# A change to a kernel

A Trainium2 kernel in raw Bass. Each change is traced through the code before it is run; then its result is given, and at the end why.

## The inputs

From the reference program:

~~~python
kernel_name = 'mk_gnn_resnorm_d4_gnn_r32_1eed57'
~~~

The reference program's inputs, by name, type and shape:

~~~text
x: float32 [50000, 128]
src: int32 [100000]
dst: int32 [100000]
L0_gnn_W1: float32 [128, 256]
L0_gnn_b1: float32 [256]
L0_gnn_W2: float32 [256, 128]
L0_gnn_b2: float32 [128]
L1_gnn_ws0: float32 [128, 256]
L1_gnn_wn0: float32 [128, 256]
L1_gnn_b0: float32 [256]
L1_gnn_ws1: float32 [256, 256]
L1_gnn_wn1: float32 [256, 256]
L1_gnn_b1: float32 [256]
L1_gnn_ws2: float32 [256, 128]
L1_gnn_wn2: float32 [256, 128]
L1_gnn_b2: float32 [128]
L2_gnn_W_msg: float32 [128, 128]
L2_gnn_b_msg: float32 [128]
L2_gnn_W_att: float32 [256, 1]
L2_gnn_b_att: float32 [1]
L2_gnn_W_ih: float32 [384, 128]
L2_gnn_b_ih: float32 [384]
L2_gnn_W_hh: float32 [384, 128]
L2_gnn_b_hh: float32 [384]
L2_gnn_gamma: float32 [128]
L2_gnn_beta: float32 [128]
L3_gnn_W_neigh: float32 [128, 128]
L3_gnn_b_neigh: float32 [128]
L3_gnn_W_self: float32 [128, 128]
L3_gnn_b_self: float32 [128]
~~~

## The kernel

This version passes the check below. Parts that the changes do not touch are left out, as marked.

~~~python
import math
from contextlib import ExitStack
import concourse.bass as bass
from concourse import mybir
F32 = mybir.dt.float32
F32R = mybir.dt.float32r
BF16 = mybir.dt.bfloat16
I32 = mybir.dt.int32
U32 = mybir.dt.uint32
ALU = mybir.AluOpType
ACT = mybir.ActivationFunctionType
AX_X = mybir.AxisListType.X
P = 128
D = 128
HID = 256
NODES = 50000
EDGES = 100000
BLK = 4
# ... lines 19 to 42 left out
AHEAD = 11
# ... lines 44 to 49 left out
KEEP = 4
# ... lines 51 to 127 left out
def build_program(nc, x, src, dst, w1, b1, w2, b2, ws0, wn0, sb0, ws1, wn1, sb1, ws2, wn2, sb2,
# ... lines 129 to 139 left out
    t_h = dram("t_h", (2 * NPAD, HID))
# ... lines 141 to 150 left out
    sums_by_width = {w: dram(f"sums_{w}", (NPAD + 2 * P, w)) for w in (D, MW, HID)}
# ... lines 152 to 174 left out
    w1_s = sb("w1_s", [P, HID])
# ... lines 176 to 178 left out
    ws0_s = sb("ws0_s", [P, HID])
    wn0_s = sb("wn0_s", [P, HID])
    sb0_r = sb("sb0_r", [P, 2, HID])
    ws1_s = sb("ws1_s", [P, 2, HID])
    wn1_s = sb("wn1_s", [P, 2, HID])
    sb1_c = sb("sb1_c", [P, 2])
    wuv_s = sb("wuv_s", [P, 2, HID])
# ... lines 186 to 199 left out
    bank = [top.enter_context(nc.psum_tensor(f"bank{i}", [P, 512], F32)) for i in range(8)]
# ... lines 201 to 211 left out
        def sem(self, name):
            self.own_sems.append(nc.alloc_semaphore(f"{self.name}_{name}"))
            return self.own_sems[-1]
        def sems(self, name, n=2):
            return [self.sem(f"{name}{u}") for u in range(n)]
    def weight_loads():
# ... lines 218 to 221 left out
        loads = [
# ... lines 223 to 226 left out
            (wuv_s[:, :, 0:D], ws2.rearrange("(k p) f -> p k f", p=P)),
            (wuv_s[:, :, D:HID], wn2.rearrange("(k p) f -> p k f", p=P)),
# ... lines 229 to 238 left out
        for k in range(2):
            loads += [(sb0_r[:, k, :], row(sb0, HID)), (bm_r[:, k, 0:D], row(b_msg, D)),
                      (bm_r[:, k, D:D + 1], row(b_att, 1))]
        return loads
    def sort_and_scale():
        with ExitStack() as ctx:
# ... lines 245 to 278 left out
            xin = [tmp(f"x{u}", [P, GRP]) for u in range(AHEAD)]
            made, padded, got, weighted = sem("made"), sem("padded"), sem("got"), sem("weights")
            chain, cast, marked = sem("chain"), sem("cast"), sem("marked")
            turned, kept, zeroed = sem("turned"), sem("kept"), sem("zeroed")
# ... lines 283 to 319 left out
            def _(sp):
                def load_rows(t):
                    if t == T - 1:
                        sp.dma_start(xin[t % AHEAD][0:LASTP, :],
                                     x[(T - 1) * GRP:NODES, :].rearrange("(p b) f -> p (b f)", b=BLK))\
                          .then_inc(loaded[t % AHEAD], 16)
                    else:
                        sp.dma_start(xin[t % AHEAD][:, :], group_of(x[0:(T - 1) * GRP, :], t))\
# ... lines 328 to 344 left out
                for t in range(T):
                    sp.wait_ge(scaled, t + 1)
                    sp.dma_start(group_of(t_x0[0:NPAD, :], t), xin[t % AHEAD][:, :])\
# ... lines 348 to 358 left out
            def _(pe):
                pe.wait_ge(made, MADE)
                for n in range(4):
                    pe.matmul(bank[4 + n][:, :], zeros[:, 0:P], zeros[:, :], start=True, stop=False,
                              skip_group_check=True)
# ... lines 364 to 371 left out
                pe.wait_ge(kept, 4)
                for n in range(2):
                    pe.matmul(bank[2 + n][:, :], zeros[:, 0:P], zeros[:, :], start=True, stop=False,
                              skip_group_check=True)
                pe.wait_ge(parted, 1)
                pe.matmul(bank[0][:, 0:COLS], ones[:, :], part[:, :], start=True, stop=True).then_inc(started, 1)
                def shift_piece(i):
                    pe.wait_ge(cummed, i + 1)
                    a, b = PIECES[i]
                    pe.matmul(bank[1][:, a:b], below[:, :], cum[:, a + 1:b + 1, BLK - 1], start=True, stop=False,
                              skip_group_check=True)
                    pe.matmul(bank[1][:, a:b], corner[:, :], cum[:, a:b, BLK - 1], start=False, stop=True,
                              skip_group_check=True).then_inc(shifted, 1)
                for n in range(ROUNDS):
# ... lines 386 to 388 left out
                    for c0 in range(n * PACK, min(n * PACK + PACK, EC)):
                        to, off = max(first_slot(c0), 0), first_slot(c0)
                        while to < min(off + OFFS, SLOTS):
                            upto = min(off + OFFS, SLOTS, (to // P + 1) * P)
                            last = pe.matmul(
# ... lines 394 to 397 left out
                                start=False, stop=False, skip_group_check=True)
                            to = upto
                        to, off = max(first_cell(c0), 0), first_cell(c0)
                        while to < min(off + CELLS, T * BLK):
                            upto = min(off + CELLS, T * BLK, (to // 256 + 1) * 256)
                            last = pe.matmul(
# ... lines 404 to 406 left out
                                start=False, stop=False, skip_group_check=True)
# ... lines 408 to 420 left out
            def _(act):
                act.wait_ge(turned, 1)
                act.activation(s_t[:, LEAD:LEAD + 512], bank[0][:, :], ACT.Copy).then_inc(kept, 1)
                act.activation(s_t[:, LEAD + 512:CW], bank[1][:, 0:CW - LEAD - 512], ACT.Copy).then_inc(kept, 1)
# ... lines 425 to 429 left out
                for t in range(T):
# ... lines 431 to 434 left out
                    for b in range(BLK):
                        f = slice(b * D, (b + 1) * D)
                        last = act.activation(xin[t % AHEAD][:, f], xin[t % AHEAD][:, f], ACT.Copy,
# ... lines 438 to 443 left out
            def _(dve):
# ... lines 445 to 483 left out
                dve.tensor_copy(d_t[:, LEAD:LEAD + 512], bank[2][:, :]).then_inc(kept, 1)
# ... lines 485 to 501 left out
                dve.tensor_tensor(above[:, :], d[:, :], bound[:, :], ALU.is_ge).then_inc(kept, 1)
                dve.wait_ge(kept, 4)
# ... lines 504 to 676 left out
    class EdgeRows:
        def __init__(self, ph, table, width, split=False):
# ... lines 679 to 723 left out
        def take_hi(self, act, q):
# ... lines 725 to 727 left out
            act.activation(self.hi[:, a:b, :], self.rows[:, a:b, :], ACT.Copy).then_inc(self.split, 1)
# ... lines 729 to 751 left out
        def sum_by_feature(self, pe, q, banks, close=True):
            todo = pieces(q.r, not (isinstance(q.t, int) and q.t >= T // SG * SG))
            for h, to in enumerate(banks):
                for i, (k, a, b, off) in enumerate(todo):
                    sources = ((self.hi, k), (self.lo, k)) if self.halves else ((self.rows, self.ring(q) + k),)
                    for s, (part, at) in enumerate(sources):
                        last = pe.matmul(to[:, a:b], part[:, at, h * P:(h + 1) * P],
                                         self.onehot[:, k, off:off + b - a], start=(i + s == 0),
                                         stop=(close and i + 1 == len(todo) and s + 1 == len(sources)),
                                         skip_group_check=True)
# ... lines 762 to 875 left out
    def kept_slab(kept, q):
        return kept[:, bass.ds(q.use(KEEP) * GRP, GRP)]
# ... lines 878 to 914 left out
    def general_sums(table, width, kind="rows"):
        JUNK = NPAD + P
        sums = sums_by_width[width]
        with ExitStack() as ctx:
# ... lines 919 to 936 left out
            parted, added, copied = ph.sem("parted"), ph.sem("added"), ph.sem("copied")
# ... lines 938 to 941 left out
            def _(sp):
# ... lines 943 to 958 left out
                sp.wait_ge(added, 16 * EC)
# ... lines 960 to 973 left out
            def _(pool):
# ... lines 975 to 984 left out
                with pool.Fori(0, EC) as c:
# ... lines 986 to 997 left out
                    pool.indirect_dma_start(
                        out=sums, out_offset=bass.IndirectOffsetOnAxis(ap=to_now[:, :], axis=0),
                        in_=part[:, :], in_offset=None, compute_op=ALU.add).then_inc(added, 16)
# ... lines 1001 to 1017 left out
            def _(dve):
# ... lines 1019 to 1027 left out
                with dve.Fori(0, EC) as c:
# ... lines 1029 to 1033 left out
                    dve.wait_ge(added, c * 16)
# ... lines 1035 to 1059 left out
    def scale_degrees():
        with ExitStack() as ctx:
# ... lines 1062 to 1067 left out
            turned, kept, link = ph.sem("turned"), ph.sem("kept"), ph.sem("link")
            block = ctx.enter_context(nc.Block())
            @block.sync
            def _(sp):
                sp.dma_start(deg[:, :], deg_d).then_inc(got, 16)
                sp.wait_ge(made, 2)
                sp.dma_start(dinv_d, root[:, :]).then_inc(kept, 16)
                sp.dma_start(inv_d, b[:, :]).then_inc(kept, 16)
                sp.wait_ge(kept, 32)
# ... lines 1077 to 1112 left out
    def scale_x():
        with ExitStack() as ctx:
            ph = Phase(ctx, "sx")
            xin, xout = ph.pair("in", [P, GRP], n=4), ph.pair("out", [P, GRP], n=4)
# ... lines 1117 to 1119 left out
            def _(sp):
                over_groups(sp, [(0, lambda q: load_x(sp, q, xin, loaded, scaled)),
# ... lines 1122 to 1125 left out
            def _(act):
                def scale(q):
# ... lines 1128 to 1130 left out
                    for b in range(BLK):
                        last = act.activation(xout[q.r][:, b * D:(b + 1) * D], xin[q.r][:, b * D:(b + 1) * D],
                                              ACT.Copy, scale=col(dinv_n, q.t * BLK + b))
# ... lines 1134 to 1143 left out
    def gcn_first():
        with ExitStack() as ctx:
            ph = Phase(ctx, "g1")
            e = EdgeRows(ph, t_x0, D, split=True)
            own_rows, xin = ph.pair("own", [P, GRP]), ph.pair("x", [P, GRP])
            scale_row = ph.pair("scale", [P, GRP])
            agg = ph.pair("agg", [P, GRP])
            hid = ph.pair("hid", [P, 2, GRP])
            hout, rout = ph.pair("hout", [P, GRP]), ph.pair("rout", [P, GRP])
# ... lines 1153 to 1161 left out
            def _(sp):
                over_groups(sp, [
                    (0, lambda q: load(sp, q, own_rows[q.u][:, :], own_group(t_x0, q.t), loaded[q.u], e.summed)),
                    (1, lambda q: load(sp, q, scale_row[q.u][:, :], row_of(dinv_d, q.t), loaded_s[q.u], agged)),
                    (6, lambda q: load_x(sp, q, xin, loaded_x, rested)),
                    (7, lambda q: store(sp, q, group_of(t_h0[0:NPAD, :], q.t), hout[q.u][:, :], scaled, st_h)),
                    (8, lambda q: store(sp, q, group_of(r1, q.t), rout[q.u][:, :], rested, st_r))])
                all_stored(sp, st_h, st_r)
            @block.tensor
            def _(pe):
                def sums(q):
# ... lines 1173 to 1177 left out
                    for b in range(BLK):
                        last = pe.matmul(nodes(bank[q.u])[:, b, :], own_rows[q.u][:, b * D:(b + 1) * D],
                                         id_own1[:, :], start=False, stop=(b == BLK - 1),
                                         skip_group_check=True)
# ... lines 1182 to 1190 left out
                def down(q):
# ... lines 1192 to 1194 left out
                    for b in range(BLK):
                        for h in range(2):
                            last = pe.matmul(bank[4 + q.u][:, b * D:(b + 1) * D],
                                             hid[q.u][:, h, b * P:(b + 1) * P], w2_s[:, h, :],
                                             start=(h == 0), stop=(h == 1), skip_group_check=True)
# ... lines 1200 to 1202 left out
            def _(act):
                def relu(q):
# ... lines 1205 to 1207 left out
                    for h in range(2):
                        last = act.activation(hid[q.u][:, h, :], bank[2 + 4 * q.u + h][:, :], ACT.Relu,
                                              bias=b1_c[:, h:h + 1])
                    last.then_inc(relued, 1)
                def scale(q):
# ... lines 1213 to 1216 left out
                    for b in range(BLK):
                        last = act.activation(hout[q.u][:, b * D:(b + 1) * D],
                                              bank[4 + q.u][:, b * D:(b + 1) * D], ACT.Copy,
# ... lines 1220 to 1223 left out
            def _(dve):
# ... lines 1225 to 1231 left out
                def rest(q):
# ... lines 1233 to 1236 left out
                    for b in range(BLK):
                        f = slice(b * D, (b + 1) * D)
                        last = dve.scalar_tensor_tensor(out=rout[q.u][:, f], in0=hout[q.u][:, f],
                                                        scalar=col(dinv2_n, q.t * BLK + b),
                                                        in1=xin[q.u][:, f], op0=ALU.mult, op1=ALU.add)
                    last.then_inc(link, 1)
                    dve.wait_ge(link, q.t + 1)
                    dve.tensor_tensor(rout[q.u][:, :], rout[q.u][:, :],
# ... lines 1245 to 1247 left out
    def gcn_second():
        with ExitStack() as ctx:
# ... lines 1250 to 1255 left out
            loaded, added, stored = ph.sems("loaded", 4), ph.sem("added"), ph.sems("stored", 4)
# ... lines 1257 to 1263 left out
            def _(sp):
                over_groups(sp, [
                    (3, lambda q: load(sp, q, rest[q.r][:, :], group_of(r1, q.t), loaded[q.r], added, 4)),
# ... lines 1267 to 1295 left out
            def _(act):
                def hold(q):
# ... lines 1298 to 1300 left out
                    act.activation(planes(agg[q.u]), nodes(bank[q.u]), ACT.Copy).then_inc(held, 1)
                def weight(q):
                    act.wait_ge(turned, q.t + 1)
                    if not is_first(q.t):
                        act.wait_ge(added, q.t - 1)
                    for b in range(BLK):
                        last = act.activation(scaled[q.u][:, b * D:(b + 1) * D],
                                              bank[2 + q.u][:, b * D:(b + 1) * D], ACT.Copy,
# ... lines 1309 to 1315 left out
                def catch(q):
# ... lines 1317 to 1319 left out
                    act.activation(xt[q.u][:, :], bank[4 + q.u][:, :], ACT.Copy).then_inc(caught, 1)
                over_groups(act, [(7, catch), (2, hold), (4, lambda q: ln.root(act, q)), (3, weight), (5, apply)])
            @block.vector
            def _(dve):
                def add(q):
# ... lines 1325 to 1328 left out
                    dve.tensor_tensor(z[q.r][:, :], scaled[q.u][:, :], rest[q.r][:, :], ALU.add)\
                       .then_inc(added, 1)
                    dve.wait_ge(added, q.t + 1)
                    ln.take_stats(dve, q, z[q.r])
                e.on_vector(dve, [(0, lambda q: e.prepare(dve, q)), (4, lambda q: ln.invert(dve, q)), (3, add)])
    def sage_first():
        with ExitStack() as ctx:
# ... lines 1336 to 1341 left out
            pre, hout = ph.pair("pre", [P, BLK * HID]), ph.pair("hout", [P, BLK * HID], n=4)
# ... lines 1343 to 1356 left out
                                        caught, st_t))])
                all_stored(sp, stored, st_t)
            @block.tensor
            def _(pe):
                def sums(q):
                    e.fetched(pe, q)
                    if not is_first(q.t):
                        pe.wait_ge(agged, q.t - 1)
                    e.sum_by_feature(pe, q, [bank[q.u]]).then_inc(e.summed, 1)
                def dense(q):
                    pe.wait_ge(agged, q.t + 1)
                    if not is_first(q.t):
                        pe.wait_ge(biased, q.t - 1)
                    for b in range(BLK):
                        to = bank[4 + 2 * q.u + b // 2][:, (b % 2) * HID:(b % 2 + 1) * HID]
                        pe.matmul(to, xt[q.r][:, b * P:(b + 1) * P], ws0_s[:, :], start=True, stop=False,
                                  skip_group_check=True)
                        last = pe.matmul(to, agg[q.u][:, b * P:(b + 1) * P], wn0_s[:, :], start=False,
                                         stop=True, skip_group_check=True)
                    last.then_inc(hidden, 1)
                def cross(q):
                    pe.wait_ge(relued, q.t + 1)
                    if not (isinstance(q.t, int) and q.t < 1):
                        pe.wait_ge(caught, q.t)
                    for h in range(2):
                        for b in range(BLK):
                            last = pe.transpose(bank[2 + h][:, b * P:(b + 1) * P],
                                                hout[q.r][:, b * HID + h * P:b * HID + (h + 1) * P], ident[:, :])
                    last.then_inc(crossed, 1)
                over_groups(pe, [(1, sums), (3, dense), (6, cross)])
            @block.scalar
            def _(act):
                def relu(q):
                    act.wait_ge(biased, q.t + 1)
                    if not is_first(q.t, 4):
                        act.wait_ge(stored[q.r], q.m * 16)
                        act.wait_ge(crossed, q.t - 3)
                    act.activation(hout[q.r][:, :], pre[q.u][:, :], ACT.Relu).then_inc(relued, 1)
                def catch(q):
                    act.wait_ge(crossed, q.t + 1)
                    if not is_first(q.t):
                        act.wait_ge(st_t[q.u], q.n * 16)
                    for h in range(2):
                        last = act.activation(ht[q.u][:, h, :], bank[2 + h][:, :], ACT.Copy)
                    last.then_inc(caught, 1)
                over_groups(act, [(7, catch), (5, relu), (0, lambda q: e.take_hi(act, q))])
            @block.vector
            def _(dve):
                def mean(q):
                    dve.wait_ge(loaded[q.r], q.m * 16 + 16)
                    dve.wait_ge(e.summed, q.t + 1)
                    if not is_first(q.t):
                        dve.wait_ge(hidden, q.t - 1)
                    dve.scalar_tensor_tensor(out=planes(agg[q.u]), in0=planes(xt[q.r]), scalar=own[:, 0:1],
                                             in1=nodes(bank[q.u]), op0=ALU.mult, op1=ALU.add)\
                       .then_inc(link, 1)
                    dve.wait_ge(link, q.t + 1)
                    dve.wait_ge(loaded_s[q.u], q.n * 16 + 16)
                    dve.tensor_tensor(agg[q.u][:, :], agg[q.u][:, :], scale_row[q.u][:, :], ALU.mult)\
                       .then_inc(agged, 1)
                def bias(q):
                    dve.wait_ge(hidden, q.t + 1)
                    if not is_first(q.t):
                        dve.wait_ge(relued, q.t - 1)
                    for i in range(2):
                        last = dve.tensor_tensor(pre[q.u][:, i * 512:(i + 1) * 512], bank[4 + 2 * q.u + i][:, :],
                                                 sb0_r[:, :, :].rearrange("p b f -> p (b f)"), ALU.add)
                    last.then_inc(biased, 1)
                e.on_vector(dve, [(2, mean), (4, bias), (0, lambda q: e.prepare_split(dve, q))])
    def sage_second():
        with ExitStack() as ctx:
            ph = Phase(ctx, "s2")
            e = EdgeRows(ph, t_h, HID, split=True)
            scale_row = ph.pair("scale", [P, GRP])
            xin = ph.pair("x", [P, GRP])
            ht, agg = ph.pair("ht", [P, 2, GRP], n=4), ph.pair("agg", [P, 2, GRP])
            hid = ph.pair("hid", [P, 2, GRP])
            vout, rout = ph.pair("vout", [P, GRP]), ph.pair("rout", [P, GRP])
            loaded, loaded_s, loaded_x = ph.sems("loaded", 4), ph.sems("loaded_s"), ph.sems("loaded_x")
            agged, link, link2 = ph.sem("agged"), ph.sem("link"), ph.sem("link2")
# ... lines 1437 to 1443 stand in the diff
            @block.sync
            def _(sp):
                def loads(q):
                    load(sp, q, ht[q.r][:, :, :].rearrange("p h g -> p (h g)"), slab_of(htt, q.t), loaded[q.r],
                         hidden, 4)
                    load(sp, q, scale_row[q.u][:, :], row_of(inv_d, q.t), loaded_s[q.u], agged)
                over_groups(sp, [
                    (0, loads),
                    (2, lambda q: load(sp, q, xin[q.u][:, :], own_group(t_x1, q.t), loaded_x[q.u],
                                       rested)),
                    (3, lambda q: store(sp, q, group_of(t_v[0:NPAD, :], q.t), vout[q.u][:, :], kept, st_v)),
                    (3, lambda q: store(sp, q, group_of(r2, q.t), rout[q.u][:, :], rested, st_r))])
                all_stored(sp, st_v, st_r)
            @block.tensor
            def _(pe):
                def sums(q):
                    e.fetched(pe, q)
                    if not is_first(q.t):
                        pe.wait_ge(agged, q.t - 1)
                    e.sum_by_feature(pe, q, [bank[2 * q.u], bank[2 * q.u + 1]]).then_inc(e.summed, 1)
                def across(q):
                    pe.wait_ge(agged, q.t + 1)
                    if not (isinstance(q.t, int) and q.t < 1):
                        pe.wait_ge(relued, q.t)
                    for o in range(2):
                        for k, (w, r) in enumerate(((ws1_s, ht[q.r]), (wn1_s, agg[q.u]))):
                            for h in range(2):
                                last = pe.matmul(bank[4 + o][:, :], w[:, h, o * P:(o + 1) * P], r[:, h, :],
                                                 start=(k + h == 0), stop=(k + h == 2))
                    last.then_inc(hidden, 1)
                def down(q):
                    pe.wait_ge(relued, q.t + 1)
# ... lines 1476 to 1488 stand in the diff
            def _(act):
                def relu(q):
                    act.wait_ge(hidden, q.t + 1)
                    if not is_first(q.t):
                        act.wait_ge(lowered, q.t - 1)
                    for h in range(2):
                        last = act.activation(hid[q.u][:, h, :], bank[4 + h][:, :], ACT.Relu,
                                              bias=sb1_c[:, h:h + 1])
                    last.then_inc(relued, 1)
                def keep(q):
                    act.wait_ge(lowered, q.t + 1)
# ... lines 1500 to 1506 stand in the diff
                def mean(q):
                    dve.wait_ge(loaded[q.r], q.m * 16 + 16)
                    dve.wait_ge(e.summed, q.t + 1)
                    if not is_first(q.t):
                        dve.wait_ge(hidden, q.t - 1)
                    for h in range(2):
                        last = dve.scalar_tensor_tensor(out=planes(agg[q.u][:, h, :]), in0=planes(ht[q.r][:, h, :]),
                                                        scalar=own[:, 0:1], in1=nodes(bank[2 * q.u + h]),
                                                        op0=ALU.mult, op1=ALU.add)
                    last.then_inc(link, 1)
                    dve.wait_ge(link, q.t + 1)
                    dve.wait_ge(loaded_s[q.u], q.n * 16 + 16)
                    for h in range(2):
                        last = dve.tensor_tensor(agg[q.u][:, h, :], agg[q.u][:, h, :], scale_row[q.u][:, :],
                                                 ALU.mult)
                    last.then_inc(agged, 1)
                def rest(q):
                    dve.wait_ge(lowered, q.t + 1)
# ... lines 1525 to 1531 stand in the diff
                                      sb2_r[:, :, :].rearrange("p b f -> p (b f)"), ALU.add)\
                       .then_inc(link2, 1)
                    dve.wait_ge(link2, q.t + 1)
                    dve.wait_ge(kept, q.t + 1)
                    for b in range(BLK):
                        f = slice(b * D, (b + 1) * D)
                        last = dve.scalar_tensor_tensor(out=rout[q.u][:, f], in0=vout[q.u][:, f],
                                                        scalar=col(selfinv_n, q.t * BLK + b),
                                                        in1=rout[q.u][:, f], op0=ALU.mult, op1=ALU.add)
                    last.then_inc(rested, 1)
                e.on_vector(dve, [(0, lambda q: e.prepare_split(dve, q)), (1, mean), (3, rest)])
    def sage_third():
        with ExitStack() as ctx:
            ph = Phase(ctx, "s3")
            e = EdgeRows(ph, t_v, D)
            ln = LayerNorm(ph)
            rest, z, x2 = ph.pair("rest", [P, GRP]), ph.pair("z", [P, GRP], n=4), ph.pair("x2", [P, GRP])
            xt, mout = ph.pair("xt", [P, GRP]), ph.pair("mout", [P, BLK * MW])
            loaded, added, turned = ph.sems("loaded"), ph.sem("added"), ph.sem("turned")
            held, timed, biased = ph.sem("held"), ph.sem("timed"), ph.sem("biased")
            st_x, st_m = ph.sems("stored_x"), ph.sems("stored_m")
            scaled, weighted = ph.pair("scaled", [P, GRP]), ph.sem("weighted")
            agg, caught, flipped = ph.pair("agg", [P, GRP]), ph.sem("caught"), ph.sem("flipped")
            asks, st_a = ph.pair("asks", [P, BLK]), ph.sems("stored_a")
            hx, st_h, noted, hidden = ph.pair("hx", [P, GRP]), ph.sems("stored_h"), ph.sem("noted"), ph.sem("hidden")
            block = ctx.enter_context(nc.Block())
            @block.gpsimd
            def _(pool):
                e.fetch(pool)
            @block.sync
            def _(sp):
                over_groups(sp, [
                    (4, lambda q: load(sp, q, rest[q.u][:, :], group_of(r2, q.t), loaded[q.u], added)),
                    (11, lambda q: store(sp, q, slab_of(x2t, q.t), xt[q.u][:, :], held, st_x)),
                    (13, lambda q: store(sp, q, slab_of(hxt, q.t), hx[q.u][:, :], noted, st_h)),
                    (13, lambda q: store(sp, q, group_of(t_m[0:NPAD, :], q.t), mout[q.u][:, :], biased, st_m)),
                    (13, lambda q: store(sp, q, asks_d[bass.ds(q.t, 1), :].rearrange("o (p b) -> (o p) b", b=BLK),
                                         asks[q.u][:, :], biased, st_a))])
                all_stored(sp, st_x, st_m, st_a, st_h)
            @block.tensor
            def _(pe):
                def sums(q):
                    e.fetched(pe, q)
                    if not is_first(q.t):
                        pe.wait_ge(caught, q.t - 1)
                    e.sum_by_feature(pe, q, [bank[q.u]]).then_inc(e.summed, 1)
                def flip(q):
                    pe.wait_ge(caught, q.t + 1)
                    if not is_first(q.t):
                        pe.wait_ge(weighted, q.t - 1)
                    for b in range(BLK):
                        last = pe.transpose(bank[2 + q.u][:, b * P:(b + 1) * P],
                                            agg[q.u][:, b * P:(b + 1) * P], ident[:, :])
                    last.then_inc(flipped, 1)
                def turn(q):
                    pe.wait_ge(ln.applied, q.t + 1)
                    if not (isinstance(q.t, int) and q.t < 1):
                        pe.wait_ge(held, q.t)
                    for b in range(BLK):
                        last = pe.transpose(bank[4][:, b * P:(b + 1) * P],
                                            x2[q.u][:, b * D:(b + 1) * D], ident[:, :])
                    last.then_inc(turned, 1)
                def message(q):
                    pe.wait_ge(held, q.t + 1)
                    if not (isinstance(q.t, int) and q.t < 1):
                        pe.wait_ge(noted, q.t)
                    pe.matmul(bank[5][:, :], whh_s[:, 2 * P:3 * P], xt[q.u][:, :], start=True, stop=True)\
                      .then_inc(hidden, 1)
                    if not (isinstance(q.t, int) and q.t < 1):
                        pe.wait_ge(biased, q.t)
                    for b in range(BLK):
                        last = pe.matmul(bank[6 + b // 2][:, (b % 2) * MW:(b % 2 + 1) * MW],
                                         xt[q.u][:, b * P:(b + 1) * P], wm_s[:, :], start=True, stop=True,
                                         skip_group_check=True)
                    last.then_inc(timed, 1)
                over_groups(pe, [(3, flip), (1, sums), (11, message), (9, turn)])
            @block.scalar
            def _(act):
                def catch(q):
                    act.wait_ge(e.summed, q.t + 1)
                    if not is_first(q.t):
                        act.wait_ge(flipped, q.t - 1)
                    act.activation(planes(agg[q.u]), nodes(bank[q.u]), ACT.Copy).then_inc(caught, 1)
                def weight(q):
                    act.wait_ge(flipped, q.t + 1)
                    if not is_first(q.t):
                        act.wait_ge(added, q.t - 1)
                    for b in range(BLK):
                        last = act.activation(scaled[q.u][:, b * D:(b + 1) * D],
                                              bank[2 + q.u][:, b * D:(b + 1) * D], ACT.Copy,
# ... lines 1622 to 1627 left out
                def hold(q):
# ... lines 1629 to 1632 left out
                    act.activation(xt[q.u][:, :], bank[4][:, :], ACT.Copy).then_inc(held, 1)
                def note(q):
# ... lines 1635 to 1637 left out
                    act.activation(hx[q.u][:, :], bank[5][:, :], ACT.Copy).then_inc(noted, 1)
# ... lines 1639 to 1641 left out
            def _(dve):
                def add(q):
# ... lines 1644 to 1647 left out
                    dve.tensor_tensor(z[q.r][:, :], scaled[q.u][:, :], rest[q.u][:, :], ALU.add)\
                       .then_inc(added, 1)
                    dve.wait_ge(added, q.t + 1)
# ... lines 1651 to 1665 left out
    def attend(kept):
        XS = 8
        with ExitStack() as ctx:
# ... lines 1669 to 1688 left out
            def new_h(q):
                return kept_slab(kept, q) if q.d % KEEP == 0 else hn[q.u][:, :]
# ... lines 1691 to 1716 left out
            def _(pe):
                def sums(q):
# ... lines 1719 to 1723 left out
                    for b in range(BLK):
                        last = pe.matmul(nodes(bank[q.u])[:, b, :], mine[q.u][:, b, :],
                                         id_own[:, :], start=False, stop=(b == BLK - 1),
                                         skip_group_check=True)
# ... lines 1728 to 1746 left out
            def _(act):
# ... lines 1748 to 1756 left out
                def weigh(q):
# ... lines 1758 to 1762 left out
                    for b in range(BLK):
                        last = act.activation(mine[q.u][:, b, :], own_rows[q.u][:, b * MW:b * MW + D],
                                              ACT.Copy, scale=att[q.u][:, b:b + 1])
                    last.then_inc(mailed, 1)
                def hold(q):
# ... lines 1768 to 1770 left out
                    act.activation(planes(agg[q.u]), nodes(bank[q.u]), ACT.Copy).then_inc(agged, 1)
# ... lines 1772 to 1853 left out
    def batch_normed(kept):
        XS = 8
        with ExitStack() as ctx:
            ph = Phase(ctx, "bn")
            ln = PairedLayerNorm(ph)
            hin, xin = ph.pair("h", [P, GRP], n=XS), ph.pair("x", [P, GRP], n=XS)
# ... lines 1860 to 1864 left out
            def _(sp):
                def loads(q):
# ... lines 1867 to 1869 left out
                    load(sp, q, xin[s][:, :], slab_of(x2t, q.t), loaded_x[s], turned, XS)
# ... lines 1871 to 1883 left out
            def _(pe):
                def join(q):
# ... lines 1886 to 1890 left out
                    for b in range(BLK):
                        f = slice(b * P, (b + 1) * P)
                        pe.matmul(bank[s][:, f], y[q.r][:, f], ident[:, :], start=True, stop=False,
                                  skip_group_check=True)
                        last = pe.matmul(bank[s][:, f], xin[s][:, f], ident[:, :], start=False, stop=True,
                                         skip_group_check=True)
# ... lines 1897 to 1899 left out
            def _(dve):
                def scale(q):
# ... lines 1902 to 1904 left out
                    h = hin[s][:, :] if s % KEEP else kept_slab(kept, q)
# ... lines 1906 to 1913 left out
    def combine():
        with ExitStack() as ctx:
# ... lines 1916 to 1920 left out
            loaded, held, dense_done, added = ph.sems("loaded"), ph.sem("held"), ph.sem("dense"), ph.sem("added")
# ... lines 1922 to 1941 left out
            def _(pe):
# ... lines 1943 to 1952 left out
                def dense(q):
                    pe.wait_ge(held, q.t + 1)
                    if not is_first(q.t):
                        pe.wait_ge(added, q.t - 1)
                    for b in range(BLK):
                        to = bank[4 + q.u][:, b * D:(b + 1) * D]
                        pe.matmul(to, agg[q.u][:, b * P:(b + 1) * P], wn_s[:, :], start=True, stop=False,
                                  skip_group_check=True)
                        last = pe.matmul(to, xt[q.u][:, b * P:(b + 1) * P], wsx_s[:, :], start=False,
                                         stop=True, skip_group_check=True)
# ... lines 1963 to 1965 left out
            def _(act):
                def hold(q):
# ... lines 1968 to 1970 left out
                    act.activation(planes(agg[q.u]), nodes(bank[q.u]), ACT.Copy)
                    act.activation(xt[q.u][:, :], bank[2 + q.u][:, :], ACT.Copy).then_inc(held, 1)
# ... lines 1973 to 1978 left out
            def _(dve):
                def add(q):
# ... lines 1981 to 1983 left out
                    dve.tensor_tensor(z[q.r][:, :], bank[4 + q.u][:, :],
                                      b3_r[:, :, :].rearrange("p b f -> p (b f)"), ALU.add)\
                       .then_inc(added, 1)
                    dve.wait_ge(added, q.t + 1)
# ... lines 1988 to 1994 left out
    with top:
# ... lines 1996 to 2005 left out
        if_general((general_sums, t_h, HID))
# ... lines 2007 to 2010 left out
        with nc.sbuf_tensor("kept", [P, -(-T // KEEP) * GRP], F32) as kept:
            attend(kept)
            batch_constants()
            batch_normed(kept)
# ... lines 2015 to 2039 left out
~~~

## The check

Each version is built for the chip and then run in the instruction-level simulator with its race detector on. The run must end, and the outputs must be finite and agree with the reference within bounds. A version can fail by a data race, a semaphore race, a deadlock, NaN or inf, wrong values, a read of memory that it has not written, or a refusal by the build. The simulator fills memory that was never written with NaN and refuses most reads of bytes that still belong to an earlier tile.

## Change 1, to the kernel above

~~~diff
--- before.py
+++ after.py
@@ -1437,7 +1437,12 @@
             hidden, relued, lowered = ph.sem("hidden"), ph.sem("relued"), ph.sem("lowered")
             kept, added, rested = ph.sem("kept"), ph.sem("added"), ph.sem("rested")
             st_v, st_r = ph.sems("stored_v"), ph.sems("stored_r")
+            kept_first, added_first = ph.sem("kept_first"), ph.sem("added_first")
             block = ctx.enter_context(nc.Block())
+            def half_of(tile, i):
+                return tile[:, :].rearrange("p (b f) -> p b f", b=BLK)[:, 2 * i:2 * i + 2, :]
+            def lowered_half(i, w):
+                return bank[6 + i][:, :].rearrange("p (b f) -> p b f", f=HID)[:, :, w * D:(w + 1) * D]
             @block.gpsimd
             def _(pool):
                 e.fetch(pool)
@@ -1476,13 +1481,11 @@
                     if not (isinstance(q.t, int) and q.t < 1):
                         pe.wait_ge(kept, q.t)
                         pe.wait_ge(added, q.t)
-                    for w in range(2):
-                        for b in range(BLK):
-                            for h in range(2):
-                                last = pe.matmul(bank[6 + w][:, b * D:(b + 1) * D],
-                                                 hid[q.u][:, h, b * P:(b + 1) * P],
-                                                 wuv_s[:, h, w * D:(w + 1) * D],
-                                                 start=(h == 0), stop=(h == 1), skip_group_check=True)
+                    for b in range(BLK):
+                        for h in range(2):
+                            last = pe.matmul(bank[6 + b // 2][:, (b % 2) * HID:(b % 2 + 1) * HID],
+                                             hid[q.u][:, h, b * P:(b + 1) * P], wuv_s[:, h, :],
+                                             start=(h == 0), stop=(h == 1), skip_group_check=True)
                     last.then_inc(lowered, 1)
                 over_groups(pe, [(1, sums), (2, across), (3, down)])
             @block.scalar
@@ -1500,7 +1503,9 @@
                     if not is_first(q.t):
                         act.wait_ge(st_v[q.u], q.n * 16)
                         act.wait_ge(rested, q.t - 1)
-                    act.activation(vout[q.u][:, :], bank[7][:, :], ACT.Copy).then_inc(kept, 1)
+                    act.activation(half_of(vout[q.u], 0), lowered_half(0, 1), ACT.Copy).then_inc(kept_first, 1)
+                    act.wait_ge(added_first, q.t + 1)
+                    act.activation(half_of(vout[q.u], 1), lowered_half(1, 1), ACT.Copy).then_inc(kept, 1)
                 over_groups(act, [(0, lambda q: e.take_hi(act, q)), (2, relu), (3, keep)])
             @block.vector
             def _(dve):
@@ -1525,7 +1530,10 @@
                     dve.wait_ge(loaded_x[q.u], q.n * 16 + 16)
                     if not is_first(q.t):
                         dve.wait_ge(st_r[q.u], q.n * 16)
-                    dve.tensor_tensor(rout[q.u][:, :], bank[6][:, :], xin[q.u][:, :], ALU.add)\
+                    dve.tensor_tensor(half_of(rout[q.u], 1), lowered_half(1, 0), half_of(xin[q.u], 1), ALU.add)\
+                       .then_inc(added_first, 1)
+                    dve.wait_ge(kept_first, q.t + 1)
+                    dve.tensor_tensor(half_of(rout[q.u], 0), lowered_half(0, 0), half_of(xin[q.u], 0), ALU.add)\
                        .then_inc(added, 1)
                     dve.wait_ge(added, q.t + 1)
                     dve.tensor_tensor(rout[q.u][:, :], rout[q.u][:, :],
~~~

### Trace

1. The diff, hunk by hunk.
- Hunk 1 adds semaphores `kept_first` and `added_first`, and the views `half_of` (SBUF tile as [128, 4, 128], blocks 2i and 2i+1) and `lowered_half` (bank 6+i as [128, 2, 256], columns w·128 to (w+1)·128).
- Hunk 2 rewrites `down` on TensorE: 8 matmuls of 256 columns into `bank[6 + b // 2]`, with all of `wuv_s[:, h, :]` as the moving operand.
- Hunk 3 splits the copy in `keep` on ScalarE into a read of bank 6, a wait on `added_first`, and a read of bank 7, both into `vout[q.u]`.
- Hunk 4 splits the add in `rest` on VectorE into a read of bank 7, a wait on `kept_first`, and a read of bank 6, both into `rout[q.u]`.

2. Layout that `down` writes. With HID = 256: b=0 writes bank 6 columns 0:256, b=1 bank 6 columns 256:512, b=2 bank 7 columns 0:256, b=3 bank 7 columns 256:512. Each output is 1024 bytes per partition and lies inside one 2 KiB bank. The stationary operand `hid[q.u][:, h, b * P:(b + 1) * P]` is [128, 128]; the moving operand is [128, 256], under the limit of 512. `weight_loads` fills `wuv_s[:, :, 0:D]` from `ws2` and `wuv_s[:, :, D:HID]` from `wn2`, so within each block the first 128 columns are the old w=0 product and the last 128 the old w=1 product. All 1024 columns of the two banks are written.

3. Does the second `start=True` in a bank spoil the first block? The order is (b0,h0,start), (b0,h1,stop), (b1,h0,start), (b1,h1,stop). The Trainium skill, PSUM — Partial Sum Buffer, states that a starting matmul clears the written-bits of the bank, not the data, and that matmuls start and complete in program order. Block 0 is finished before block 1 clears the bits, and b1,h1 adds onto columns whose bits b1,h0 has just set. No two groups are open together. The same ordering makes `last.then_inc(lowered, 1)` on (b3,h1) cover all eight.

4. Do the views pick the right values? `lowered_half(0, 1)` is bank 6 columns 128:256 and 384:512, the `wn2` product of blocks 0 and 1. `half_of(vout, 0)` is columns 0:128 and 128:256, blocks 0 and 1. `lowered_half(1, 1)` gives blocks 2 and 3 into `vout` columns 256:512. For `rest`, `lowered_half(1, 0)` is bank 7 columns 0:128 and 256:384, the `ws2` product of blocks 2 and 3, added to `xin` columns 256:512. `lowered_half(0, 0)` pairs with columns 0:256. The definition of GRP is left out; the printed `rout[q.u][:, f]` slices over BLK blocks of D and the old add against a 512-column bank give 512. Every operand is [128, 2, 128] fp32, the steps stay inside a partition's row, and each `tensor_tensor` has one PSUM input. The values equal the old ones.

5. Can ScalarE and VectorE meet in one bank? The same PSUM page warns that two engines in one bank and quadrant collide even when both read disjoint columns. Name the accesses for group t: A0 (ScalarE, bank 6), A1 (ScalarE, bank 7), V1 (VectorE, bank 7), V0 (VectorE, bank 6). For t=0, A0 raises `kept_first` to 1 on completion and V0 stands behind `dve.wait_ge(kept_first, q.t + 1)`, value 1. V1 raises `added_first` to 1 and A1 stands behind `act.wait_ge(added_first, q.t + 1)`. A0 with V1 may overlap, on banks 6 and 7; V0 with A1 may overlap, on banks 6 and 7. For t=5 both thresholds are 6, and each semaphore has a single incrementing instruction per group, so value 6 means the access of group 5. The last group waits for T on both, after exactly T increments. Each bank has its two readers in a fixed order.

6. Across groups. A0 of t+1 waits `lowered >= t+2`, which needs `down(t+1)`, which waits `kept >= t+1` (A1 of t) and `added >= t+1` (V0 of t). V1 of t+1 waits on the same `lowered` value. So the readers of t+1 follow V0 and A1 of t through TensorE.

7. Does `down(t+1)` overwrite a bank still read by A0 or V1 of group t? For the readers of banks 6 and 7 its waits name only `kept` and `added`, now raised by A1 and V0. V0 of t started after `kept_first >= t+1`, the completion of A0, so `added >= t+1` implies that A0 is done. A1 started after `added_first >= t+1`, so `kept >= t+1` implies that V1 is done. For t=0, `down(1)` waits kept 1 and added 1, which covers all four reads by semaphores alone, with no appeal to queue order.

8. Later readers of the split writes. The bias add after `dve.wait_ge(added, q.t + 1)` reads all of `rout[q.u]`, including columns 256:512 written by V1. V1 carries its increment on `added_first`, and VectorE does not wait on that. The Trainium skill, VectorE: DVE Perf Modes, says that a same-engine read after a write is stale without a semaphore, and that a semaphore or one intervening VectorE op removes this. V0 intervenes, the queue is strict FIFO, and the wait is on the completion of V0. The final `scalar_tensor_tensor` also waits `kept >= q.t + 1`, which implies V1 through A1. The read of `vout` columns 0:256 is ordered by VectorE's own wait on `kept_first`, columns 256:512 by `kept`. The store of `vout` is handed `kept`; the body of `store` is left out. A0 precedes A1 on ScalarE's FIFO queue and only A1 raises `kept`, the pattern of one increment on the last of several instructions, as in `relu`.

9. Reuse of slots. The waits on `st_v[q.u]`, `rested`, `st_r[q.u]` and `loaded_x[q.u]` stand before A0 and V1, so they guard both halves. The next load of `xin[q.u]` is handed `rested`, raised after V0 and after `kept`. No wait is removed by the diff.

10. Can the cross waits form a cycle? ScalarE issues A0 before it waits on `added_first`; VectorE issues V1 before it waits on `kept_first`. A0 of t needs `lowered >= t+1`, `rested >= t-1` and a store of group t-2. V1 of t needs `lowered >= t+1`, the load of `xin` and a store of group t-2. The new edge is that ScalarE stalls until VectorE reaches `rest(t)`. Before that, VectorE runs `prepare_split` and `mean` of later groups. `keep` is the last stage in ScalarE's list and shares lag 3 with `rest`, so `take_hi` and `relu` of the same round are already issued when ScalarE stalls. `mean` needs `e.summed` from `sums`, first in TensorE's round, and `hidden` from an earlier `across`; neither depends on `keep(t)`. The bodies of `over_groups`, `on_vector` and `prepare_split` are left out; on the printed lags and list order nothing ahead of V1 needs a ScalarE instruction behind A1.

11. Resources. Two semaphores are added against the 256 on the core, of which some are reserved; no SBUF or PSUM is allocated.

12. Weighing. Values, flags, bank exclusion and counts all close. The riskiest new access is V0 reading bank 6 beside A0, closed by `dve.wait_ge(kept_first, q.t + 1)`, with its mirror closed by `act.wait_ge(added_first, q.t + 1)`. The weaker points are the bias add reading V1's half, closed by `dve.wait_ge(added, q.t + 1)` on the later V0, and a stall cycle through the unseen scheduling helpers. The version is expected to pass.

Verdict before the run: it passes the check (chance of passing: 87 in 100).

### Result

The version passed the check. It also gave the right result on a Trainium2 chip.

## Why change 1 passed

A near version failed with a data race:

~~~text
PsumBankConflict: PSUM bank conflict (core 0): DVE READ(bank6) and the earlier Activation READ(bank6) both use PSUM bank 6, partitions 0-31, and nothing orders them: the earlier instruction is Activation instruction #2567 and engine DVE is only synchronized with Activation instructions through #2564.
Prior Instruction I-15677 : ACT Activation wait:S[s2_lowered]>=1 out=[dt.float32@s2_vout0_set:[[512, 128], [1, 256]]] in=[dt.float32@bank6_set+128:[[512, 128], [256, 2], [1, 128]], 0, 1, 0] func=ActivationFunctionType.Copy 
[cut]
~~~

From that version to this one:

~~~diff
--- before.py
+++ after.py
@@ -1438,4 +1438,5 @@
             kept, added, rested = ph.sem("kept"), ph.sem("added"), ph.sem("rested")
             st_v, st_r = ph.sems("stored_v"), ph.sems("stored_r")
+            kept_first, added_first = ph.sem("kept_first"), ph.sem("added_first")
             block = ctx.enter_context(nc.Block())
             def half_of(tile, i):
@@ -1503,7 +1504,7 @@
                         act.wait_ge(st_v[q.u], q.n * 16)
                         act.wait_ge(rested, q.t - 1)
-                    for i in range(2):
-                        last = act.activation(half_of(vout[q.u], i), lowered_half(i, 1), ACT.Copy)
-                    last.then_inc(kept, 1)
+                    act.activation(half_of(vout[q.u], 0), lowered_half(0, 1), ACT.Copy).then_inc(kept_first, 1)
+                    act.wait_ge(added_first, q.t + 1)
+                    act.activation(half_of(vout[q.u], 1), lowered_half(1, 1), ACT.Copy).then_inc(kept, 1)
                 over_groups(act, [(0, lambda q: e.take_hi(act, q)), (2, relu), (3, keep)])
             @block.vector
@@ -1530,8 +1531,9 @@
                     if not is_first(q.t):
                         dve.wait_ge(st_r[q.u], q.n * 16)
-                    for i in range(2):
-                        last = dve.tensor_tensor(half_of(rout[q.u], i), lowered_half(i, 0), half_of(xin[q.u], i),
-                                                 ALU.add)
-                    last.then_inc(added, 1)
+                    dve.tensor_tensor(half_of(rout[q.u], 1), lowered_half(1, 0), half_of(xin[q.u], 1), ALU.add)\
+                       .then_inc(added_first, 1)
+                    dve.wait_ge(kept_first, q.t + 1)
+                    dve.tensor_tensor(half_of(rout[q.u], 0), lowered_half(0, 0), half_of(xin[q.u], 0), ALU.add)\
+                       .then_inc(added, 1)
                     dve.wait_ge(added, q.t + 1)
                     dve.tensor_tensor(rout[q.u][:, :], rout[q.u][:, :],
~~~

The new matmul layout puts both products in both banks: banks 6 and 7 each hold a `ws2` half for VectorE and a `wn2` half for ScalarE. Before the change, `bank[7][:, :]` was ScalarE's and `bank[6][:, :]` VectorE's, so the two never met.

The rule comes from the Trainium skill, PSUM — Partial Sum Buffer: two engines in one bank and quadrant collide, read against read and on disjoint columns too. The message applies the same rule.

In the near version both loops ran `for i in range(2)`, so both engines began on bank 6 once `lowered` arrived. The message names ScalarE's copy into `s2_vout0_set`, waiting on `s2_lowered>=1` and reading `bank6_set+128` as [256, 2], [1, 128]. That is `lowered_half(0, 1)` of group 0, columns 128:256 and 384:512. The text of the VectorE instruction is cut; the only printed VectorE read of bank 6 in `sage_second` is the add from `lowered_half(0, 0)`, columns 0:128 and 256:384.

This version starts the engines on opposite banks and then swaps them. `dve.wait_ge(kept_first, q.t + 1)` holds VectorE's bank 6 read until ScalarE's completes. `act.wait_ge(added_first, q.t + 1)` does the mirror for bank 7; no run of a version lacking only that wait is shown. Each engine issues its first read before its cross wait, so the pair forms no cycle.

The trace in hindsight. The forecast was right. Step 5 decided it: it named the read-against-read bank collision and closed it with the waits on `kept_first` and `added_first`; the near version's message shows the bank 6 case. Step 7 showed `kept` and `added` still cover all four reads. 

Step 4 inferred GRP = 512, steps 8 and 9 rested on the left-out bodies of `store` and `load`, and step 10 on `over_groups`, `on_vector` and `prepare_split`. The pass settles that no stall cycle forms and that the checker accepts the bias add reading columns 256:512 behind `added`. The chip run gave the right result, which does not prove every timing.

To carry over. When a matmul layout change makes ScalarE and VectorE read the same PSUM bank, list each engine's reads bank by bank and find a semaphore ordering every same-bank pair, even for reads of disjoint columns. Check also that each engine issues its signalling read before its cross wait.
